# A change to a kernel

A Trainium2 kernel in raw Bass. Each change is traced through the code before it is run; then its result is given, and at the end why.

## The inputs

From the reference program:

~~~python
kernel_name = 'mk_cond_seq_d4_seqx_r4_55b397'
~~~

The reference program's inputs, by name, type and shape:

~~~text
x: float32 [2, 1024, 256]
cond_256: float32 [2, 64]
L0_cond_attn_gamma_w: float32 [256, 64]
L0_cond_attn_beta_w: float32 [256, 64]
L0_cond_W_q: float32 [256, 256]
L0_cond_W_k: float32 [256, 256]
L0_cond_W_v: float32 [256, 256]
L0_cond_W_o: float32 [256, 256]
L0_cond_attn_alpha_w: float32 [256, 64]
L0_cond_ffn_gamma_w: float32 [256, 64]
L0_cond_ffn_beta_w: float32 [256, 64]
L0_cond_gate_w: float32 [1024, 256]
L0_cond_hidden_w: float32 [1024, 256]
L0_cond_out_w: float32 [256, 1024]
L0_cond_out_b: float32 [256]
L0_cond_ffn_alpha_w: float32 [256, 64]
L1_cond_weight: float32 [256]
L1_cond_bias: float32 [256]
L1_cond_lin_w: float32 [256, 64]
L1_cond_lin_b: float32 [256]
L2_cond_norm_w: float32 [256, 64]
L2_cond_up_w: float32 [2048, 256]
L2_cond_down_w: float32 [256, 1024]
L3_cond_Wd: float32 [128, 256]
L3_cond_bd: float32 [128]
L3_cond_Wu: float32 [256, 128]
L3_cond_bu: float32 [256]
L3_cond_Wdd: float32 [32768, 64]
L3_cond_bdd: float32 [32768]
L3_cond_Wdu: float32 [32768, 64]
L3_cond_bdu: float32 [32768]
~~~

## The kernel

This version passes the check below. Parts that the changes do not touch are left out, as marked.

~~~python
from contextlib import ExitStack
import concourse.bass as bass
from concourse import mybir
F32 = mybir.dt.float32
F32R = mybir.dt.float32r
BF16 = mybir.dt.bfloat16
ALU = mybir.AluOpType
ACT = mybir.ActivationFunctionType
AX = mybir.AxisListType
B, S, D = 2, 1024, 256
T = B * S
P = 128
KD = D // P
CH = 512
NCH = T // CH
HEADS, HD = 16, 16
JH = 4
NQ = HEADS // JH
QUADS = B * NQ
NCOND = 64
HID = 1024
NJ = HID // P
BN = 128
KT = S // P
ROWS = 6 * HD
# ... lines 26 to 28 left out
MAXTILES = JH * KT * 2
RING = 3
UCOLS = (2 * KD * HID + NJ * D) // QUADS
HGROUPS = 16
GW = 4 * CH
# ... lines 34 to 37 left out
NORM = ("N1", "N2", "N3", "W W1", "W2", "W3", "S S1", "S2", "S3", "S4", "S5")
# ... lines 39 to 44 left out
def schedule():
# ... lines 46 to 50 left out
    def chain(c, begin, kinds, places):
        for group, at in zip(kinds, places):
            behind[min(begin + at, len(behind) - 1)] += [(kind, c) for kind in group.split()]
# ... lines 54 to 77 left out
def build(nc, x_in, cond_in, condw_in, vecs_in, w1_in, wo_in, ffn_in, up_in, down_in,
          hyp_in, wd_in, bdd_in, wu_in, bdu_in, ident_in, out):
    ctx = ExitStack()
    with ctx:
        origin = -(-nc.sbuf_base // 32) * 32
        cursor = [origin]
        def place(name, shape, dtype):
            size = 2 if dtype == BF16 else 4
            for n in shape[1:]:
                size *= n
            at = cursor[0]
            cursor[0] += -(-size // 32) * 32
            assert cursor[0] <= nc.sbuf_usable_end, (name, cursor[0])
            return nc.alloc_sbuf_tensor_at(name, list(shape), dtype, offset=at)
        def sem(name):
            return ctx.enter_context(nc.semaphore(name))
# ... lines 94 to 98 left out
        cv = place("cv", [P, 8, KD, B], F32)
        tar = place("tar", [P, KD, B], F32)
        ln_scale = place("ln_scale", [P, KD], F32)
        ln_bias = place("ln_bias", [P, KD, B], F32)
        norm_s = place("norm_s", [P, KD, B], F32)
        fa_bias = place("fa_bias", [P, KD, B], F32)
# ... lines 105 to 109 left out
        wd_hi = place("wd_hi", [P, B, KD, BN], F32R)
        wd_lo = place("wd_lo", [P, B, KD, BN], F32R)
        wu_hi = place("wu_hi", [P, B, D], F32R)
        wu_lo = place("wu_lo", [P, B, D], F32R)
        ffn_at = cursor[0]
        ffn_hi = place("ffn_hi", [P, QUADS * UCOLS], F32R)
        ffn_lo = place("ffn_lo", [P, QUADS * UCOLS], F32R)
# ... lines 117 to 124 left out
        v_all = place("v_all", [P, QUADS, KT, JH * HD], F32)
# ... lines 126 to 129 left out
        cond = place("cond", [NCOND, B], F32)
# ... lines 131 to 135 left out
        rstd1 = place("rstd1", [P, 2, CH], F32)
        xn1 = place("xn1", [P, 2, KD, CH], F32)
        hf1 = place("hf1", [P, 2, KD, CH], F32)
        parts = place("parts", [P, 2, 4, 3, CH], BF16)
        rem = place("rem", [P, 4, CH], F32)
        cursor[0] = block_at
        q_st = place("q_st", [P, RING, JH * S], BF16)
        k_st = place("k_st", [P, RING, JH * S], BF16)
        probs = place("probs", [P, 2, JH, CH], F32)
        av_sb = place("av_sb", [P, 2, CH], F32)
        v_aug = place("v_aug", [P, KT, JH, 2 * HD], F32)
        hyp_w = place("hyp_w", [P, 2, GW], F32)
# ... lines 148 to 153 stand in the diff
        max_rem = place("max_rem", [32, P], F32)
        hd = place("hd", [P, B, KD, BN], F32)
        hu = place("hu", [P, B, D], F32)
        wd_raw = place("wd_raw", [P, KD, BN], F32)
        bdd_raw = place("bdd_raw", [P, KD, BN], F32)
        wu_raw = place("wu_raw", [P, D], F32)
        bdu_raw = place("bdu_raw", [P, D], F32)
        cursor[0] = phase_at
        o_c = place("o_c", [P, KD, CH], F32)
        l_c = place("l_c", [P, KD, CH], F32)
        o4_hi = place("o4_hi", [P, KD, CH], F32R)
        o4_lo = place("o4_lo", [P, KD, CH], F32R)
# ... lines 166 to 176 left out
        gf = place("gf", [P, 2, CH], F32)
        g_hi = place("g_hi", [P, 3, CH], F32R)
        g_lo = place("g_lo", [P, 3, CH], F32R)
        ht = place("ht", [P, 2, HID], F32)
        amax = place("amax", [P, 4, 4], F32)
        qb = place("qb", [P, 2, HID], BF16)
        qt = place("qt", [P, NJ, P], BF16)
        ytok = place("ytok", [P, 2, D], F32)
        dnf = place("dnf", [P, CH], F32)
        dn_hi = place("dn_hi", [P, CH], F32R)
        dn_lo = place("dn_lo", [P, CH], F32R)
        osb = place("osb", [P, 2, CH], F32)
# ... lines 189 to 195 stand in the diff
        def three(pe, dst, pairs, start=True, stop=True):
            n = len(pairs)
            for i, (w_hi, w_lo, x_hi, x_lo) in enumerate(pairs):
                nc.tensor.matmul(dst, w_hi, x_hi, start=start and i == 0, stop=False)
                nc.tensor.matmul(dst, w_lo, x_hi, start=False, stop=False)
                last = nc.tensor.matmul(dst, w_hi, x_lo, start=False, stop=stop and i == n - 1)
            return last
        x_loaded = [sem(f"x_loaded{c}") for c in range(NCH)]
        cond_loaded, w1_loaded, down_loaded = sem("cond_loaded"), sem("w1_loaded"), sem("down_loaded")
        vecs_loaded, ident_loaded = sem("vecs_loaded"), sem("ident_loaded")
        const_set = sem("const_set")
        cond_ready, cv_done = sem("cond_ready"), sem("cv_done")
# ... lines 208 to 218 left out
        with nc.Block() as block:
            @block.sync
            def _(sp):
                x_v = x_in.rearrange("(k p) t -> p k t", p=P)
                sp.dma_start(x_t[:, :, cs(0)], x_v[:, :, cs(0)]).then_inc(x_loaded[0], 16)
# ... lines 224 to 227 left out
                for c in range(1, NCH):
                    sp.dma_start(x_t[:, :, cs(c)], x_v[:, :, cs(c)]).then_inc(x_loaded[c], 16)
# ... lines 230 to 232 left out
                for c in range(NCH):
                    for m in range(4):
                        sp.wait_ge(qk_lo, 4 * c + m + 1)
                        quad = (c // 2) * NQ + 2 * (m % 2)
                        dst = d_qk[m // 2, :, quad:quad + 2, :, (c % 2) * CH:(c % 2 + 1) * CH]
                        sp.dma_start(dst.rearrange("a i r t -> (i r) a t"),
# ... lines 239 to 244 left out
            def _(pool):
# ... lines 246 to 251 left out
                for c in range(NCH):
                    for k in range(KD):
                        pool.wait_ge(hf1_done, 2 * c + k + 1)
                        pool.wait_ge(h_hi_done, 2 * c + k + 1)
                        nc.gpsimd.tensor_tensor(h_lo[:, k, cs(c)], hf1[:, c % 2, k, :],
                                                h_hi[:, k, cs(c)].bitcast(F32),
# ... lines 258 to 268 left out
            def _(act):
                def square(c):
# ... lines 271 to 273 left out
                    nc.scalar.activation(sq1[:, c % 2], x_t[:, :, cs(c)],
# ... lines 275 to 282 left out
                for c in range(NCH):
# ... lines 284 to 289 left out
                    for k in range(KD):
                        b = c // 2
                        nc.scalar.activation(h_hi[:, k, cs(c)], xn1[:, c % 2, k, :], ACT.Identity,
# ... lines 293 to 313 left out
            def _(dve):
# ... lines 315 to 322 left out
                nc.vector.tensor_copy(cv[:].rearrange("p m k b -> p (m k b)"),
                                      ps[:, 7, 0:8 * KD * B]).then_inc(cv_done, 1)
                dve.wait_ge(cv_done, 1)
                sum_squares(1)
                for c in range(NCH):
                    b = c // 2
                    dve.wait_ge(std1_done, c + 1)
                    nc.vector.reciprocal(rstd1[:, c % 2], std1[:, c % 2]).then_inc(rstd1_done, 1)
# ... lines 331 to 333 left out
                    nc.vector.tensor_tensor(
                        xn1[:, c % 2], x_t[:, :, cs(c)],
                        rstd1[:, c % 2].unsqueeze(1).broadcast_to([P, KD, CH]),
# ... lines 337 to 346 left out
                def ternary():
# ... lines 348 to 355 left out
                    nc.vector.reciprocal(wmean[:, 2:3], wmean[:, 1:2]).then_inc(tern_step, 1)
# ... lines 357 to 365 left out
                for c in range(NCH):
# ... lines 367 to 372 left out
                    for h in range(2):
                        dve.wait_ge(v_ready, 2 * c + h + 1)
                        kt = (c % 2) * 4 + 2 * h
                        nc.vector.tensor_copy(
                            v_all[:, (c // 2) * NQ:(c // 2 + 1) * NQ, kt:kt + 2, :],
                            ps[:, 4 + h, :].rearrange("p (t q f) -> p q t f", t=2, q=NQ),
# ... lines 379 to 401 left out
            def _(pe):
                pe.wait_ge(cond_loaded, 32)
                for m in range(8):
                    for k in range(KD):
                        col = (m * KD + k) * B
                        last = nc.tensor.matmul(ps[:, 7, col:col + B],
# ... lines 408 to 416 left out
                for c in range(NCH):
                    pe.wait_ge(h_hi_done, 2 * c + 2)
                    pe.wait_ge(h_lo_done, 2 * c + 2)
                    for m in range(4):
# ... lines 421 to 424 left out
                        three(pe, ps[:, m, :], [
                            (w1_hi[:, k, m * P:(m + 1) * P], w1_lo[:, k, m * P:(m + 1) * P],
                             h_hi[:, k, cs(c)], h_lo[:, k, cs(c)]) for k in range(KD)
                        ]).then_inc(qk_ready, 1)
                    for t in range(CH // P):
                        if c >= 1 and t % 2 == 0:
                            pe.wait_ge(v_copied, 2 * (c - 1) + t // 2 + 1)
                        ts = slice(c * CH + t * P, c * CH + (t + 1) * P)
# ... lines 433 to 437 left out
                    if c == 1:
                        pe.wait_ge(wsum_done, 1)
                        nc.tensor.matmul(ps[:, 6, 0:1], mean_w[:], wmean[:, 0:1], start=True,
                                         stop=True).then_inc(wsum_ready, 1)
        stack_loaded, neg_loaded = sem("stack_loaded"), sem("neg_loaded")
        ones_set, v_ones_set = sem("ones_set"), sem("v_ones_set")
        hypc_zeroed, hypc_loaded = sem("hypc_zeroed"), sem("hypc_loaded")
        max_ready, max_done = sem("max_ready"), sem("max_done")
        neg_ready, neg_t_ready, neg_split = sem("neg_ready"), sem("neg_t_ready"), sem("neg_split")
        neg_zeroed = sem("neg_zeroed")
        st_ready = sem("st_ready")
        exp_done = sem("exp_done")
# ... lines 450 to 455 stand in the diff
        hyp_stored = [sem("hyp_stored0"), sem("hyp_stored1")]
        unit_loaded, unit_hi, unit_lo = sem("unit_loaded"), sem("unit_hi"), sem("unit_lo")
        gen_loaded, gen_base_loaded, gen_step = (sem("gen_loaded"), sem("gen_base_loaded"),
                                                 sem("gen_step"))
        CLOSE = STEPS - 4
        AHEAD = MAXTILES - CLOSE * 4
# ... lines 462 to 467 stand in the diff
            flat = buf[0:rows].rearrange("p r c -> p (r c)")
            return flat[:, bass.ds(slot * (JH * S) + at, width)]
        with nc.Block() as block:
            @block.sync
            def _(sp):
                def load_stack(quad, slot):
                    for t, (buf, which) in enumerate(((q_st, Q_PARTS), (k_st, K_PARTS))):
                        for g, part in enumerate(which):
                            src = d_qk[t, part].rearrange("i (p j) t -> i p (j t)", j=JH)
                            if isinstance(quad, int):
                                src = src[quad]
                            else:
                                src = src[bass.ds(quad, 1)].rearrange("i p f -> (i p) f")
                            flat = buf[HD * g:HD * (g + 1)].rearrange("p r c -> p (r c)")
                            dst = (flat[:, slot * JH * S:(slot + 1) * JH * S]
                                   if isinstance(slot, int)
                                   else flat[:, bass.ds(slot * (JH * S), JH * S)])
                            sp.dma_start(dst, src).then_inc(stack_loaded, 16)
                def load_neg(quad, slot):
                    for g in range(3):
                        flat = q_st[ROWS + g:ROWS + g + 1].rearrange("p r c -> p (r c)")
                        dst = (flat[:, slot * JH * S:(slot + 1) * JH * S] if isinstance(slot, int)
                               else flat[:, bass.ds(slot * (JH * S), JH * S)])
                        sp.dma_start(dst.rearrange("o (r q) -> o r q", q=P),
                                     max_parts[:, g, :]).then_inc(neg_loaded, 16)
                def load_group(group, gi):
                    src = (hyp_in[:, group * GW:(group + 1) * GW] if isinstance(group, int)
                           else hyp_in[:, bass.ds(group * GW, GW)])
                    sp.dma_start(hyp_w[:, gi], src).then_inc(hyp_loaded[gi], 16)
                def store_group(i, gi):
                    sp.wait_ge(hyp_out, 2 * i + gi + 2)
                    for j in range(4):
                        col = (2 * i + gi) * GW + j * CH
                        dst = (d_hyp[:, col:col + CH] if isinstance(i, int)
                               else d_hyp[:, bass.ds(col, CH)])
                        sp.dma_start(dst, hyp_sb[32 * j:32 * j + 2 * B, gi, :]).then_inc(
                            hyp_stored[gi], 16)
                def load_unit(i):
                    src = (ffn_in[:, i * UCOLS:(i + 1) * UCOLS] if isinstance(i, int)
                           else ffn_in[:, bass.ds(i * UCOLS, UCOLS)])
# ... lines 508 to 522 stand in the diff
                        load_group(2 * i + 2, 0)
                    store_group(i, 0)
                    store_av(i, 0)
                    sp.wait_ge(hyp_ready, 2 * i + 2)
                    if more:
                        load_group(2 * i + 3, 1)
                    store_group(i, 1)
                    if more:
                        sp.wait_ge(unit_lo, i + 1)
                        load_unit(i + 1)
                        sp.wait_ge(neg_split, 4 * i + 8)
                        load_neg(i + 1, (i + 1) % RING)
                    if refill:
                        sp.wait_ge(st_ready, (i + 1) * (2 * STEPS))
# ... lines 537 to 542 stand in the diff
                load_stack(0, 0)
                for gi in range(2):
                    load_group(gi, gi)
                load_unit(0)
                sp.wait_ge(hypc_zeroed, 1)
                sp.dma_start(hyp_c[0:NCOND, 0:B], cond_in).then_inc(hypc_loaded, 16)
                sp.dma_start(hyp_c[NCOND:P, B:2 * B], cond_in).then_inc(hypc_loaded, 16)
                for dst, src in ((wd_raw, wd_in), (bdd_raw, bdd_in), (wu_raw, wu_in),
                                 (bdu_raw, bdu_in)):
                    sp.dma_start(dst[:], src).then_inc(gen_base_loaded, 16)
                for quad in (1, 2):
                    sp.wait_ge(stack_loaded, quad * STACK_INC)
                    load_stack(quad, quad)
                sp.wait_ge(neg_split, 4)
                load_neg(0, 0)
                with sp.Fori(0, QUADS - RING) as i:
                    quad_moves(i, True, True)
                with sp.Fori(QUADS - RING, QUADS - 1) as i:
                    quad_moves(i, True, False)
                quad_moves(QUADS - 1, False, False)
                for gi in range(2):
                    sp.wait_ge(hyp_stored[gi], 16 + 64 * QUADS)
                half_w = HGROUPS * GW // 2
                for half in range(2):
                    for b in range(B):
                        row = d_hyp[half * B + b]
                        sp.dma_start(hd[:, b, half, :], row[0:half_w].rearrange(
# ... lines 570 to 577 stand in the diff
                pool.wait_ge(hypc_zeroed, 1)
                nc.gpsimd.memset(k_st[ROWS:P], 1.0).then_inc(ones_set, 1)
                pool.wait_ge(ones_set, 1)
                nc.gpsimd.memset(neg_max[:], 0.0).then_inc(neg_zeroed, 1)
                pool.wait_ge(neg_zeroed, 1)
                nc.gpsimd.memset(v_aug[:], 1.0).then_inc(v_ones_set, 1)
                pool.wait_ge(v_ones_set, 1)
                v_flat = v_all[:].rearrange("p i k f -> p (i k f)")
                with pool.Fori(0, QUADS) as i:
                    pool.wait_ge(av_done, i * STEPS + 2)
                    for k0, k1 in ((0, 2), (2, KT)):
                        src = v_flat[:, bass.ds(i * (KT * JH * HD) + k0 * JH * HD,
                                                (k1 - k0) * JH * HD)]
                        nc.gpsimd.tensor_copy(
                            v_aug[:, k0:k1, :, 0:HD],
                            src.rearrange("p (k j f) -> p k j f", k=k1 - k0, j=JH),
                        ).then_inc(v_staged, 1)
                    pool.wait_ge(unit_loaded, 16 * i + 16)
                    nc.gpsimd.tensor_copy(ffn_hi[:, bass.ds(i * UCOLS, UCOLS)],
                                          unit_raw[:]).then_inc(unit_hi, 1)
                    pool.wait_ge(unit_hi, i + 1)
                    nc.gpsimd.tensor_tensor(ffn_lo[:, bass.ds(i * UCOLS, UCOLS)], unit_raw[:],
                                            ffn_hi[:, bass.ds(i * UCOLS, UCOLS)].bitcast(F32),
                                            ALU.subtract).then_inc(unit_lo, 1)
            @block.scalar
            def _(act):
                def exponentials(i, s):
                    g = i * STEPS + s
                    act.wait_ge(av_done, g + 1)
                    for pair in range(2):
                        act.wait_ge(st_ready, 2 * g + pair + 1)
                        nc.scalar.activation(probs[:, s % 2, 2 * pair:2 * pair + 2, :],
                                             ps[:, ST_BANK + 2 * pair:ST_BANK + 2 * pair + 2, :],
# ... lines 611 to 617 stand in the diff
                    act.wait_ge(hyp_stored[gi], i * 64 + 16)
                    nc.scalar.copy(hyp_sb[:, gi, :], ps[:, HYP_BANK, :]).then_inc(hyp_out, 1)
                def quad_exps(i, last):
                    for s in range(STEPS):
                        if s + 1 < STEPS:
                            exponentials(i, s + 1)
                        elif not last:
                            exponentials(i + 1, 0)
                        if s % KT == KT - 1:
                            sums_out(i, s // KT)
                        if s - 2 in GEN:
                            generated_out(i, s // KT)
# ... lines 630 to 633 left out
                with act.Fori(0, QUADS - 1) as i:
                    quad_exps(i, False)
                quad_exps(QUADS - 1, True)
            @block.vector
            def _(dve):
                def maxima(quad, n0, n1):
                    for n in range(n0, n1):
                        dve.wait_ge(max_ready, quad * MAXTILES + n + 1)
                        nc.vector.reduce_max(tile_max[:, n:n + 1], ps[:, MAX_BANK + n % 2, :],
                                             AX.X).then_inc(max_done, 1)
                def close_maxima(quad, more):
                    dve.wait_ge(max_done, quad * MAXTILES + MAXTILES)
                    nc.vector.tensor_reduce(neg_max[:, 0:MAXTILES // 2],
                                            tile_max[:].rearrange("p (q h) -> p q h", h=2),
                                            axis=AX.X, op=ALU.max,
                                            negate=True).then_inc(neg_ready, 1)
                    if more:
                        dve.wait_ge(neg_ready, quad + 1)
                        maxima(quad + 1, 0, 2)
                    dve.wait_ge(neg_t_ready, quad + 1)
                    if not isinstance(quad, int) or quad > 0:
                        dve.wait_ge(neg_loaded, quad * 48)
                    neg_t = ps[0:32, HYP_BANK, 0:P]
                    for step, (dst, a, b) in enumerate((
                            (max_parts[:, 0], neg_t, None),
                            (max_rem[:], neg_t, max_parts[:, 0]),
                            (max_parts[:, 1], max_rem[:], None),
                            (max_parts[:, 2], max_rem[:], max_parts[:, 1]))):
                        if step:
                            dve.wait_ge(neg_split, quad * 4 + step)
                        if b is None:
                            nc.vector.tensor_copy(dst, a).then_inc(neg_split, 1)
                        else:
                            nc.vector.tensor_tensor(dst, a, b, ALU.subtract).then_inc(neg_split, 1)
                        if more:
# ... lines 669 to 682 stand in the diff
                jobs = []
                for b in range(B):
                    jobs.append((hd[:, b], bdd_raw[:], wd_raw[:], wd_hi[:, b], wd_lo[:, b]))
                    jobs.append((hu[:, b], bdu_raw[:], wu_raw[:], wu_hi[:, b], wu_lo[:, b]))
                for gen, bias, _, _, _ in jobs:
                    nc.vector.tensor_tensor(gen, gen, bias, ALU.add).then_inc(gen_step, 1)
                dve.wait_ge(gen_step, 4)
                for gen, _, base, _, _ in jobs:
                    nc.vector.scalar_tensor_tensor(gen, gen, 0.1, base, ALU.mult,
                                                   ALU.add).then_inc(gen_step, 1)
                dve.wait_ge(gen_step, 8)
                for gen, _, _, hi, _ in jobs:
                    nc.vector.tensor_copy(hi, gen).then_inc(gen_step, 1)
                dve.wait_ge(gen_step, 12)
# ... lines 697 to 702 stand in the diff
                    j, qt_, half = n // (2 * KT), n // 2 % KT, n % 2
                    if not isinstance(quad, int) or quad * MAXTILES + n >= 2:
                        pe.wait_ge(max_done, quad * MAXTILES + (n - 1))
                    nc.tensor.matmul(ps[:, MAX_BANK + n % 2, :],
                                     stack(q_st, slot, ROWS, j * S + qt_ * P, P),
                                     stack(k_st, slot, ROWS, j * S + half * CH, CH),
                                     start=True, stop=True).then_inc(max_ready, 1)
                def transpose_maxima(quad):
                    pe.wait_ge(neg_ready, quad + 1)
                    if not isinstance(quad, int) or quad > 0:
                        pe.wait_ge(hyp_out, 2 * quad + 1)
                    nc.tensor.transpose(ps[:, HYP_BANK, 0:P], neg_max[:],
                                        ident32[:]).then_inc(neg_t_ready, 1)
                def scores(i, slot, s, pair):
                    c, kt = s // KT, s % KT
                    pe.wait_ge(exp_done, (i * STEPS + s) * 2 + (pair + 1))
                    for j in (2 * pair, 2 * pair + 1):
                        last = nc.tensor.matmul(
                            ps[:, ST_BANK + j, :],
                            stack(k_st, slot, MROWS, j * S + kt * P, P),
                            stack(q_st, slot, MROWS, j * S + c * CH, CH),
                            start=True, stop=True)
                    last.then_inc(st_ready, 1)
                def values(i, s, half):
                    c, kt = s // KT, s % KT
                    cols = slice(half * CH // 2, (half + 1) * CH // 2)
                    whole = kt in (0, KT - 1)
                    if whole:
                        if half == 1:
                            return
                        cols = slice(0, CH)
                    if half == 0:
# ... lines 735 to 739 left out
                    for j in range(JH):
# ... lines 741 to 743 left out
                    if half == 1 or whole:
                        last.then_inc(av_done, 1)
                def generate(i, gi):
                    pe.wait_ge(hyp_loaded[gi], 16 * i + 16)
                    pe.wait_ge(hyp_out, 2 * i + (gi + 1))
                    if gi == 0:
                        pe.wait_ge(neg_split, 4 * i + 4)
                    for j in range(4):
                        last = nc.tensor.matmul(ps[32 * j:32 * j + 32, HYP_BANK, :], hyp_c[:],
                                                hyp_w[:, gi, j * CH:(j + 1) * CH],
                                                start=True, stop=True)
                    last.then_inc(hyp_ready, 1)
                def quad_products(i, tiles_of):
                    cur = i % RING
                    tiles = []
                    if tiles_of >= 1:
                        tiles += [(1, n) for n in range(AHEAD, MAXTILES)]
                    if tiles_of >= 2:
                        tiles += [(2, n) for n in range(AHEAD)]
# ... lines 763 to 784 left out
                for n in range(MAXTILES):
                    max_tile(0, 0, n)
                pe.wait_ge(stack_loaded, 2 * STACK_INC)
                for n in range(AHEAD):
                    max_tile(1, 1, n)
                    if n == 1:
                        transpose_maxima(0)
                pe.wait_ge(ones_set, 1)
                pe.wait_ge(neg_loaded, 48)
                pe.wait_ge(hypc_loaded, 32)
                for pair in range(2):
                    scores(0, 0, 0, pair)
                with pe.Fori(0, QUADS - 2) as i:
                    quad_products(i, 2)
# ... lines 799 to 805 stand in the diff
        std_done, rstd_done, scaled_done = sem("std_done"), sem("rstd_done"), sem("scaled_done")
        hf_done, n_hi_done, n_lo_done = sem("hf_done"), sem("n_hi_done"), sem("n_lo_done")
        g_ready, silu_done, gf_done = sem("g_ready"), sem("silu_done"), sem("gf_done")
        g_hi_done, g_lo_done, out_ready = sem("g_hi_done"), sem("g_lo_done"), sem("out_ready")
        y_out, x2_done, xc_done = sem("y_out"), sem("x2_done"), sem("xc_done")
        x3_done = sem("x3_done")
        u_ready, gelu_done, ht_done = sem("u_ready"), sem("gelu_done"), sem("ht_done")
        q_step, qb_done, t_ready = sem("q_step"), sem("qb_done"), sem("t_ready")
        qt_done, d_ready, y_done = sem("qt_done"), sem("d_ready"), sem("y_done")
        z_ready, x4_done, l1_ready = sem("z_ready"), sem("x4_done"), sem("l1_ready")
        dnf_done, dn_hi_done, dn_lo_done = sem("dnf_done"), sem("dn_hi_done"), sem("dn_lo_done")
        l2_ready, osb_done = sem("l2_ready"), sem("osb_done")
        out_stored = [sem("out_stored0"), sem("out_stored1")]
# ... lines 819 to 822 left out
        stat_n = nth(("S", "M", "V", "R"))
        root_n = nth(("S", "V", "R"))
        norm_n = nth(("S", "R"))
# ... lines 826 to 835 left out
        for st in steps:
            kind, c = st[0], st[1]
            tn = tile_no(c, st[2]) if kind in ("T", "D", "Z") else 0
            for f in range(KD if kind in ("W", "Y") else 1):
                root = root_n.get(st, 0) + 1
                free = {
                    "W": (x1_done, 2 * c + f + 1), "M": (xc_done, c + 1),
                    "S": (std_done, root), "V": (std_done, root), "R": (std_done, root),
# ... lines 844 to 851 left out
        def norm_read(n):
            kind, c = list(norm_n)[n]
            return (g_ready, NJ * (c + 1)) if kind == "S" else (u_ready, 2 * tile_no(c + 1, 0))
        def o4_read(n):
            kind, c = list(o4_n)[n]
            return (w_ready, 2 * c + 2) if kind == "N2" else (l1_ready, c + 1)
        def sq_read(n):
            st = list(root_n)[n]
            return (n_lo_done, 2 * norm_n[st] + 2) if st in norm_n else (sqs_done, stat_n[st] + 1)
        with nc.Block() as block:
            @block.sync
            def _(sp):
                def load_chunk(c):
                    if c:
# ... lines 866 to 875 stand in the diff
                        sp.wait_ge(up_lo_done, u - 1)
                    k, q = u // 4, u % 4
                    sp.dma_start(up_raw[:, u % 2], up_in[:, k, q * CH:(q + 1) * CH]).then_inc(
                        up_loaded[u % 2], 16)
                    if u == 3:
                        load_chunk(1)
                y_v = out.rearrange("(k p) t -> p k t", p=P)
                for st in steps:
                    if st[0] == "N3" and 1 <= st[1] < NCH - 1:
                        load_chunk(st[1] + 1)
                    if st[0] == "Y1":
                        c = st[1]
                        for f in range(KD):
                            sp.wait_ge(osb_done, 2 * c + f + 1)
                            sp.dma_start(y_v[:, f, cs(c)], osb[:, f]).then_inc(
# ... lines 891 to 905 left out
            def _(act):
                def square(st_next):
# ... lines 908 to 910 left out
                    nc.scalar.activation(sq[:], x_t[:, :, cs(st_next[1])],
# ... lines 912 to 917 left out
                for st in steps:
                    kind, c = st[0], st[1]
                    b = c // 2
                    if kind in ("N2", "X1"):
# ... lines 922 to 924 left out
                        if kind == "N2":
                            act.wait_ge(onorm_done, c + 1)
                            nc.scalar.copy(o4_hi[:], o_c[:]).then_inc(o4_hi_done, 1)
                        else:
                            act.wait_ge(x4_done, 4 * c + 4)
                            nc.scalar.copy(o4_hi[:], x_t[:, :, cs(c)]).then_inc(o4_hi_done, 1)
                    elif kind == "W2":
                        act.wait_ge(x1_done, 2 * c + 2)
                        square(("S", c))
# ... lines 934 to 962 left out
                    elif kind == "G":
                        n = NJ * c + st[2]
                        dst, src = free_act_sb(st)
                        act.wait_ge(g_ready, n + 1)
                        nc.scalar.activation(dst, src, ACT.Silu).then_inc(silu_done, 1)
# ... lines 968 to 983 left out
                    elif kind == "U":
                        n = 2 * tile_no(c, st[2]) + st[3]
                        dst, src = free_act_sb(st)
                        act.wait_ge(u_ready, n + 1)
                        nc.scalar.activation(dst, src, ACT.Gelu).then_inc(gelu_done, 1)
# ... lines 989 to 1010 left out
            def _(dve):
                def sum_squares(st_next):
                    dve.wait_ge(sq_done, root_n[st_next] + 1)
                    dve.wait_ge(stat_ready, stat_n[st_next]) if stat_n[st_next] else None
                    nc.vector.tensor_tensor(sqs[:], sq[:, 0], sq[:, 1],
                                            ALU.add).then_inc(sqs_done, 1)
                def scaled(stat, dst):
                    n = root_n[stat]
                    dve.wait_ge(rstd_done, n + 1)
                    nc.vector.tensor_tensor(dst, x_t[:, :, cs(stat[1])],
                                            std[:].unsqueeze(1).broadcast_to([P, KD, CH]),
                                            ALU.mult).then_inc(scaled_done, 1)
                    dve.wait_ge(scaled_done, n + 1)
                for st in steps:
                    kind, c = st[0], st[1]
# ... lines 1026 to 1034 stand in the diff
                        dve.wait_ge(onorm_done, c + 1)
                        dve.wait_ge(o4_hi_done, o4_n["N2", c] + 1)
                        nc.vector.tensor_tensor(o4_lo[:], o_c[:], o4_hi[:].bitcast(F32),
                                                ALU.subtract).then_inc(o4_lo_done, 1)
                    elif kind == "X2":
                        dve.wait_ge(o4_hi_done, o4_n["X1", c] + 1)
                        nc.vector.tensor_tensor(o4_lo[:], xc, o4_hi[:].bitcast(F32),
                                                ALU.subtract).then_inc(o4_lo_done, 1)
                    elif kind == "W1":
                        for f in range(KD):
                            dve.wait_ge(w_ready, 2 * c + f + 1)
                            nc.vector.scalar_tensor_tensor(
                                xc[:, f], ps[:, misc_bank(("W", c), f), :], cv[:, AA, f, b:b + 1],
                                xc[:, f], ALU.mult, ALU.add).then_inc(x1_done, 1)
                    elif kind == "W3":
                        sum_squares(("S", c))
# ... lines 1051 to 1054 left out
                    elif kind in ("S2", "V2", "R2"):
                        dve.wait_ge(std_done, root_n[kind[0], c] + 1)
                        nc.vector.reciprocal(std[:], std[:]).then_inc(rstd_done, 1)
                    elif kind == "M1":
                        dve.wait_ge(stat_ready, stat_n["M", c] + 1)
                        nc.vector.tensor_tensor(
                            xc, xc,
                            ps[:, misc_bank(("M", c)), :].unsqueeze(1).broadcast_to([P, KD, CH]),
# ... lines 1063 to 1118 left out
                    elif kind == "U":
# ... lines 1120 to 1123 left out
                        nc.vector.tensor_tensor(ht[:, t % 2, cs(jj)], act_sb[:, u],
                                                ps[:, 2 * u, :], ALU.mult).then_inc(ht_done, 1)
                    elif kind == "Q":
# ... lines 1127 to 1138 left out
                        nc.vector.reciprocal(a[:, 2:3], a[:, 1:2]).then_inc(q_step, 1)
# ... lines 1140 to 1180 left out
            def _(pe):
# ... lines 1182 to 1191 left out
                for st in steps:
                    kind, c = st[0], st[1]
                    b = c // 2
                    if kind == "W":
                        pe.wait_ge(o4_hi_done, o4_n["N2", c] + 1)
                        pe.wait_ge(o4_lo_done, o4_n["N2", c] + 1)
                        for f in range(KD):
                            fs = slice(f * P, (f + 1) * P)
# ... lines 1200 to 1202 left out
                    elif kind in ("S", "M", "V", "R"):
                        dst = take_misc(st)
                        pe.wait_ge(sqs_done, stat_n[st] + 1)
                        nc.tensor.matmul(dst, mean_w[:], sqs[:], start=True,
                                         stop=True).then_inc(stat_ready, 1)
                    elif kind == "G":
                        j = st[2]
                        banks = take_pair(st)
                        if j == 0:
                            pe.wait_ge(n_hi_done, 2 * norm_n["S", c] + 2)
                            pe.wait_ge(n_lo_done, 2 * norm_n["S", c] + 2)
                        n = norm_n["S", c] % 2
                        for which in range(2):
                            pairs = []
                            for k in range(KD):
                                at = k * 2 * HID + which * HID + j * P
                                pairs.append((ffn_hi[:, at:at + P], ffn_lo[:, at:at + P],
# ... lines 1220 to 1222 left out
                    elif kind == "O":
# ... lines 1224 to 1229 left out
                        for f in range(KD):
                            at = KD * 2 * HID + j * D + f * P
                            last = three(pe, ps[:, 4 + f, :], [
                                (ffn_hi[:, at:at + P], ffn_lo[:, at:at + P], g_hi[:, n % 3],
                                 g_lo[:, n % 3])], start=j == 0, stop=j == NJ - 1)
                        last.then_inc(out_ready, 1)
                    elif kind == "U":
# ... lines 1237 to 1243 left out
                        ts = slice(t * P, (t + 1) * P)
                        n = norm_n["R", c] % 2
                        for which in range(2):
                            us = slice(which * HID + jj * CH, which * HID + (jj + 1) * CH)
# ... lines 1248 to 1251 left out
                    elif kind == "T":
                        n = tile_no(c, st[2])
                        dst = take_misc(st).bitcast(BF16)
                        pe.wait_ge(qb_done, n + 1)
                        for j in range(NJ):
                            last = nc.tensor.transpose(dst[:, j * P:(j + 1) * P],
                                                       qb[:, n % 2, j * P:(j + 1) * P], ident16[:])
                        last.then_inc(t_ready, 1)
                    elif kind == "D":
                        n = tile_no(c, st[2])
                        dst = take_misc(st)
                        pe.wait_ge(qt_done, n + 1)
                        for j in range(NJ):
                            last = nc.tensor.matmul(dst[:, 0:D], qt[:, j], tern[:, j],
                                                    start=j == 0, stop=j == NJ - 1)
                        last.then_inc(d_ready, 1)
                    elif kind == "Z":
                        n = tile_no(c, st[2])
                        dst = take_misc(st)
                        pe.wait_ge(y_done, n + 1)
                        for k in range(KD):
                            last = nc.tensor.transpose(dst[:, k * P:(k + 1) * P],
# ... lines 1274 to 1276 left out
                    elif kind == "L":
                        dst = take_misc(st)
                        pe.wait_ge(o4_hi_done, o4_n["X1", c] + 1)
                        pe.wait_ge(o4_lo_done, o4_n["X1", c] + 1)
                        three(pe, dst, [(wd_hi[:, b, k], wd_lo[:, b, k], o4_hi[:, k], o4_lo[:, k])
                                        for k in range(KD)]).then_inc(l1_ready, 1)
                    elif kind == "Y":
                        pe.wait_ge(dn_lo_done, c + 1)
                        for f in range(KD):
                            fs = slice(f * P, (f + 1) * P)
# ... lines 1287 to 1289 left out
def laid_out(x, cond_256, L0_cond_attn_gamma_w, L0_cond_attn_beta_w, L0_cond_W_q, L0_cond_W_k,
# ... lines 1291 to 1298 left out
    def quads(w):
        return w.reshape(NQ, JH, HD, D).transpose(0, 2, 1, 3).reshape(D, D)
# ... lines 1301 to 1303 left out
    bd = np.concatenate([L3_cond_bd, np.zeros(D - BN, L3_cond_bd.dtype)])
# ... lines 1305 to 1307 left out
    wdd = L3_cond_Wdd.reshape(BN, 2, P, NCOND).transpose(1, 3, 2, 0)
    wdu = L3_cond_Wdu.reshape(D, 2, BN // 2, NCOND).transpose(1, 3, 2, 0)
    return {
# ... lines 1311 to 1322 left out
        "bdd": halves(L3_cond_bdd.reshape(BN, D).T),
        "wu": L3_cond_Wu.T,
        "bdu": L3_cond_bdu.reshape(D, BN).T,
        "ident": np.eye(P, dtype=np.float32),
    }
def kernel(**inputs):
# ... lines 1329 to 1333 left out
    for name, a in laid_out(**{k: np.asarray(v) for k, v in inputs.items()}).items():
        a = np.ascontiguousarray(a)
        arrays[f"in_{name}"] = a
        args.append(nc.dram_tensor(f"in_{name}", a.shape, mybir.dt.from_np(a.dtype),
                                   kind="ExternalInput").ap())
    y = nc.dram_tensor("out_y", (D, T), F32, kind="ExternalOutput").ap()
    build(nc, *args, y)
    r = run_bass_kernel_spmd(nc, [arrays], core_ids=[0])
    return np.ascontiguousarray(r.results[0]["out_y"].T).reshape(B, S, D)
~~~

## The check

Each version is built for the chip and then run in the instruction-level simulator with its race detector on. The run must end, and the outputs must be finite and agree with the reference within bounds. A version can fail by a data race, a semaphore race, a deadlock, NaN or inf, wrong values, a read of memory that it has not written, or a refusal by the build. The simulator fills memory that was never written with NaN and refuses most reads of bytes that still belong to an earlier tile. The race detector takes semaphore waits and drains, with what follows from them, as order. Queue order serves between TensorE's matmuls and transposes, except in the row-tile case below; on another engine it does not order a compute instruction's write after an earlier compute instruction's read, whatever the distance. It also counts as data races, when nothing orders them, two engines on one PSUM bank and 32-partition quadrant, reads included; two matmuls from different row tiles of one tiling mode into one bank and quadrant; and two Pool instructions in which different Q7 cores both read or both write the same 16 partitions, the cores being counted from each operand's start partition. A wait on an engine's compute instruction covers its earlier compute instructions. Most reads of SBUF or PSUM bytes last written under another tensor's name are refused, padding included.

## Change 1, to the kernel above

~~~diff
--- before.py
+++ after.py
@@ -148,6 +148,8 @@
         hyp_sb = place("hyp_sb", [P, 2, CH], F32)
         hyp_c = place("hyp_c", [P, 32], F32)
         unit_raw = place("unit_raw", [P, UCOLS], F32)
+        den = place("den", [P, JH * S // P], F32)
+        den_inv = place("den_inv", [P, JH * S // P], F32)
         tile_max = place("tile_max", [P, MAXTILES], F32)
         neg_max = place("neg_max", [P, P], F32)
         max_parts = place("max_parts", [32, 3, P], BF16)
@@ -189,7 +191,8 @@
         ps = ctx.enter_context(nc.psum_tensor("ps", [P, 8, CH], F32))
         d_qk = nc.dram_tensor("d_qk", (2, 3, QUADS, JH * HD, S), BF16).ap()
         d_o = nc.dram_tensor("d_o", (QUADS, JH * HD, S), F32).ap()
-        d_l = nc.dram_tensor("d_l", (QUADS, JH * HD, S), F32).ap()
+        d_l = nc.dram_tensor("d_l", (QUADS, JH, S), F32).ap()
+        d_r = nc.dram_tensor("d_r", (QUADS, JH, S), F32).ap()
         d_hyp = nc.dram_tensor("d_hyp", (2 * B, HGROUPS * GW), F32).ap()
         def cs(c):
             return slice(c * CH, (c + 1) * CH)
@@ -450,6 +453,8 @@
         av_done = sem("av_done")
         av_out = sem("av_out")
         av_stored = [sem("av_stored0"), sem("av_stored1")]
+        den_loaded, den_inverted, den_stored = (sem("den_loaded"), sem("den_inverted"),
+                                                sem("den_stored"))
         v_staged = sem("v_staged")
         hyp_loaded = [sem("hyp_loaded0"), sem("hyp_loaded1")]
         hyp_ready, hyp_out = sem("hyp_ready"), sem("hyp_out")
@@ -462,6 +467,7 @@
         GEN = (2, 9)
         ST_BANK, AV_BANK, HYP_BANK, MAX_BANK = 0, 4, 5, 6
         STACK_INC = 16 * 2 * len(Q_PARTS)
+        AV_INC = 16 * (JH + 1)
         def stack(buf, slot, rows, at, width):
             if isinstance(slot, int):
                 return buf[0:rows, slot, at:at + width]
@@ -508,15 +514,25 @@
                     sp.dma_start(unit_raw[:], src).then_inc(unit_loaded, 16)
                 def store_av(i, c):
                     sp.wait_ge(av_out, 2 * i + c + 2)
-                    for j in range(JH):
-                        for dram, row in ((d_o, 32 * j), (d_l, 32 * j + HD)):
-                            if isinstance(i, int):
-                                dst = dram[i, HD * j:HD * (j + 1), cs(c)]
-                            else:
-                                dst = dram[bass.ds(i, 1), HD * j:HD * (j + 1), cs(c)].rearrange(
-                                    "i p t -> (i p) t")
-                            sp.dma_start(dst, av_sb[row:row + HD, c, :]).then_inc(
-                                av_stored[c], 16)
+                    for dram, rows, row in [(d_l, JH, None)] + [(d_o, HD, j) for j in range(JH)]:
+                        at = slice(0, JH) if row is None else slice(HD * row, HD * (row + 1))
+                        src = (av_sb[HD:P:32, c, :] if row is None
+                               else av_sb[32 * row:32 * row + HD, c, :])
+                        if isinstance(i, int):
+                            dst = dram[i, at, cs(c)]
+                        else:
+                            dst = dram[bass.ds(i, 1), at, cs(c)].rearrange("i p t -> (i p) t")
+                        sp.dma_start(dst, src).then_inc(av_stored[c], 16)
+                def invert_denominators(i):
+                    for c in range(2):
+                        sp.wait_ge(av_stored[c], i * AV_INC + (16 + AV_INC))
+                    parts_of = [d[i:i + 1] if isinstance(i, int) else d[bass.ds(i, 1)]
+                                for d in (d_l, d_r)]
+                    src, dst = [d.rearrange("i j (a x) -> (i j a) x", x=JH * S // P)
+                                for d in parts_of]
+                    sp.dma_start(den[:], src).then_inc(den_loaded, 16)
+                    sp.wait_ge(den_inverted, i + 1)
+                    sp.dma_start(dst, den_inv[:]).then_inc(den_stored, 16)
                 def quad_moves(i, more, refill):
                     sp.wait_ge(hyp_ready, 2 * i + 1)
                     if more:
@@ -537,6 +553,7 @@
                         sp.wait_ge(stack_loaded, (i + 3) * STACK_INC)
                         load_stack(i + 3, i % RING)
                     store_av(i, 1)
+                    invert_denominators(i)
                 for s, base in ((av_stored[0], 16), (av_stored[1], 16),
                                 (hyp_stored[0], 16), (hyp_stored[1], 16)):
                     sp.sem_inc(s, base)
@@ -570,8 +587,7 @@
                             "(d n) -> d n", n=BN)).then_inc(gen_loaded, 16)
                         sp.dma_start(hu[64 * half:64 * half + 64, b, :], row[half_w:].rearrange(
                             "(n d) -> n d", d=D)).then_inc(gen_loaded, 16)
-                for c in range(2):
-                    sp.wait_ge(av_stored[c], 16 + 128 * QUADS)
+                sp.wait_ge(den_stored, 16 * QUADS)
             @block.gpsimd
             def _(pool):
                 nc.gpsimd.memset(hyp_c[:], 0.0).then_inc(hypc_zeroed, 1)
@@ -611,7 +627,7 @@
                                              ACT.Exp, scale=SCALE).then_inc(exp_done, 1)
                 def sums_out(i, c):
                     act.wait_ge(av_done, i * STEPS + (KT * (c + 1) + 2))
-                    act.wait_ge(av_stored[c], i * 128 + 16)
+                    act.wait_ge(av_stored[c], i * AV_INC + 16)
                     nc.scalar.copy(av_sb[:, c, :], ps[:, AV_BANK, :]).then_inc(av_out, 1)
                 def generated_out(i, gi):
                     act.wait_ge(hyp_ready, 2 * i + gi + 1)
@@ -669,14 +685,26 @@
                             maxima(quad + 1, 2 + step, 3 + step)
                     if more:
                         maxima(quad + 1, 6, AHEAD)
+                def invert(quad):
+                    dve.wait_ge(den_loaded, quad * 16 + 16)
+                    if not isinstance(quad, int) or quad > 0:
+                        dve.wait_ge(den_stored, quad * 16)
+                    nc.vector.reciprocal(den_inv[:], den[:]).then_inc(den_inverted, 1)
                 dve.wait_ge(neg_zeroed, 1)
                 maxima(0, 0, MAXTILES)
                 close_maxima(0, True)
-                with dve.Fori(1, QUADS - 1) as quad:
-                    maxima(quad, AHEAD, MAXTILES)
+                maxima(1, AHEAD, MAXTILES)
+                close_maxima(1, True)
+                with dve.Fori(2, QUADS - 1) as quad:
+                    maxima(quad, AHEAD, 2 * AHEAD)
+                    invert(quad - 2)
+                    maxima(quad, 2 * AHEAD, MAXTILES)
                     close_maxima(quad, True)
-                maxima(QUADS - 1, AHEAD, MAXTILES)
+                maxima(QUADS - 1, AHEAD, 2 * AHEAD)
+                invert(QUADS - 3)
+                maxima(QUADS - 1, 2 * AHEAD, MAXTILES)
                 close_maxima(QUADS - 1, False)
+                invert(QUADS - 2)
                 dve.wait_ge(gen_base_loaded, 64)
                 dve.wait_ge(gen_loaded, 16 * 4 * B)
                 step = 0
@@ -697,6 +725,7 @@
                 for gen, _, _, hi, lo in jobs:
                     nc.vector.tensor_tensor(lo, gen, hi.bitcast(F32),
                                             ALU.subtract).then_inc(gen_step, 1)
+                invert(QUADS - 1)
             @block.tensor
             def _(pe):
                 def max_tile(quad, slot, n):
@@ -799,7 +828,7 @@
                 quad_products(QUADS - 2, 1)
                 quad_products(QUADS - 1, 0)
         steps = schedule()
-        ol_loaded, linv_done, onorm_done = sem("ol_loaded"), sem("linv_done"), sem("onorm_done")
+        ol_loaded, onorm_done = sem("ol_loaded"), sem("onorm_done")
         o4_hi_done, o4_lo_done = sem("o4_hi_done"), sem("o4_lo_done")
         w_ready, x1_done = sem("w_ready"), sem("x1_done")
         sq_done, sqs_done, stat_ready = sem("sq_done"), sem("sqs_done"), sem("stat_ready")
@@ -866,10 +895,13 @@
                         sp.wait_ge(o4_lo_done, o4_n["N2", c - 1] + 1)
                     b, half = c // 2, c % 2
                     for k in range(KD):
-                        for dst, dram in ((o_c, d_o), (l_c, d_l)):
-                            rows = dram[b * NQ + 2 * k:b * NQ + 2 * k + 2, :, cs(half)]
-                            sp.dma_start(dst[:, k, :], rows.rearrange("i r t -> (i r) t")).then_inc(
-                                ol_loaded, 16)
+                        rows = d_o[b * NQ + 2 * k:b * NQ + 2 * k + 2, :, cs(half)]
+                        sp.dma_start(o_c[:, k, :], rows.rearrange("i r t -> (i r) t")).then_inc(
+                            ol_loaded, 16)
+                        for h in range(2 * JH):
+                            row = d_r[b * NQ + 2 * k + h // JH, h % JH:h % JH + 1, cs(half)]
+                            sp.dma_start(l_c[HD * h:HD * (h + 1), k, :],
+                                         row.broadcast_to([HD, CH])).then_inc(ol_loaded, 16)
                 load_chunk(0)
                 for u in range(8):
                     if u >= 2:
@@ -1026,9 +1058,7 @@
                     b = c // 2
                     xc = x_t[:, :, cs(c)]
                     if kind == "N1":
-                        dve.wait_ge(ol_loaded, 64 * c + 64)
-                        nc.vector.reciprocal(l_c[:], l_c[:]).then_inc(linv_done, 1)
-                        dve.wait_ge(linv_done, c + 1)
+                        dve.wait_ge(ol_loaded, 16 * KD * (1 + 2 * JH) * (c + 1))
                         nc.vector.tensor_tensor(o_c[:], o_c[:], l_c[:],
                                                 ALU.mult).then_inc(onorm_done, 1)
                     elif kind == "N3":
~~~

### Trace

1. The hunks, in order.
 - `den` and `den_inv` [P, 32] F32 are placed after `unit_raw`, 256 bytes more per partition.
 - `d_l` shrinks to (8, 4, 1024), and `d_r` is new with the same shape.
 - Semaphores `den_loaded`, `den_inverted` and `den_stored` are added.
 - `AV_INC` = 16 * 5 = 80.
 - `store_av` now sends five DMAs instead of eight. `invert_denominators` is new on SP.
 - `quad_moves` ends with `invert_denominators(i)`.
 - The SP tail waits on `den_stored` 128 instead of both `av_stored`.
 - `sums_out` uses `AV_INC`.
 - DVE gains `invert`, with calls spread over the maxima loop and one after the generator jobs.
 - `linv_done` goes. `load_chunk` reads `d_r` with a broadcast into `l_c`, and N1 loses its reciprocal.

2. Store counts. Each `store_av(i, c)` gives 5 * 16 = 80 on `av_stored[c]`, and the base is 16 from `sp.sem_inc(s, base)`. After quad 0 it stands at 96, after quad 3 at 336 and after quad 7 at 656. `invert_denominators` waits for `i * 80 + 96`: 96, 336, 656, each the full total. `sums_out` waits for `i * 80 + 16`: all stores of the previous quad. The increments agree with the waits.

3. Store contents. `av_sb[HD:P:32, c, :]` names partitions 16, 48, 80, 112, four rows, matching `dram[i, 0:4, cs(c)]`. The step is in dim 0, which the Trainium skill (DMA page) takes as the partition dimension. These rows are the first denominator row of each head: `v_aug` holds 1.0 in columns HD to 2*HD. `d_o` rows 16j to 16j+15 come from partitions 32j onwards, as before.

4. The round trip. `d_l[i]` is 4 * 1024 floats; with x = 32, a = 32, the view is 128 rows by 32, equal to `den`. Both halves have been waited in full before the read. `den` is reloaded for quad i+1 only after `den_inverted` reached i+1. `den_inv` is rewritten by `invert(quad)` after `den_stored` reached 16 * quad. SP stores it after `den_inverted`. Each `den_loaded` DMA has its own completed interval, so no count is met by mixed DMAs. Reads and rewrites are ordered here.

5. Is the middle of the DVE loop able to block SP and PE on each other? STEPS is left out; two query halves by KT = 8 give 16, so CLOSE = 12 and AHEAD = 64 - 48 = 16. For quad = 2, DVE reduces tiles 16 to 31 of quad 2 and then runs `invert(0)`. PE issues those tiles in `quad_products(1, 2)`, since `quad_products(i, 2)` lists `(1, n) for n in range(AHEAD, MAXTILES)`. SP reaches the load of `den` for quad 0 once `store_av(0, 1)` is finished. Before that it needs `neg_split` 8, from `close_maxima(1, True)`, already ahead of the loop, and `st_ready` 32, all of quad 0. None of these needs `invert(0)`. PE in quad 1 needs hyp group 2, neg rows for quad 1 and unit 1, all issued in `quad_moves(0)` before its new tail. The slack holds for the early and middle trips.

6. Quads 5 and 6. The Fori runs quad 2 to 6, so it inverts 0 to 4. Then `invert(5)` follows tiles 16 to 31 of quad 7, and `invert(6)` follows `close_maxima(7, False)`. SP in `quad_moves(6)` waits for `neg_split` 32, which that close supplies. The close needs `neg_loaded` 336, seven loads of 48, the last issued in `quad_moves(5)`. Its transpose needs `hyp_out` 15, from the generator copy of quad 6, whose store wait is covered by `quad_moves(5)`. Quads 5 and 6 drain without a cycle.

7. Quad 7, the last. After `invert(6)`, `den_inverted` is 7. DVE then executes, in order, `dve.wait_ge(gen_base_loaded, 64)` and `dve.wait_ge(gen_loaded, 16 * 4 * B)`, that is 128. Only after the generator jobs comes `invert(QUADS - 1)`, the eighth increment of `den_inverted`. The question is who raises `gen_loaded`, and when.

8. The SP stream reads `quad_moves(QUADS - 1, False, False)`, then the waits on `hyp_stored[gi]`, then the loops over half and b that issue `sp.dma_start(hd[...])` and `sp.dma_start(hu[...])` with `.then_inc(gen_loaded, 16)`. That is 2 * 2 * 2 = 8 DMAs of 16, exactly 128, so DVE needs every one of them. But `quad_moves(7, ...)` ends, unconditionally, with `invert_denominators(7)`. It issues the `den` load and then executes `sp.wait_ge(den_inverted, 8)`.

9. Could anything else supply either side? `den_inverted` is incremented only by the reciprocal in `invert`; there are exactly eight calls (0 to 4 in the loop, 5, 6, 7), and the eighth stands behind the wait for `gen_loaded` on DVE. The printed `gen_loaded` increments all stand behind the wait for `den_inverted` 8 on SP, and they already make the whole expected total. SP waits for DVE and DVE waits for SP. `gen_base_loaded` was issued early and does not matter. The cycle does not depend on timing.

10. Remaining places, briefly. In `load_chunk` each k issues 1 + 8 DMAs, 288 per chunk for KD = 2, and N1 waits for `16 * 2 * 9 * (c + 1)`, the same. Row h goes to partitions 16h to 16h+15, matching quad h // 4 and head h % 4. N1 then multiplies by the inverse, and no removed `linv_done` use is left in the printed lines. Reciprocal in F32 from SBUF to SBUF is legal on VectorE. The 256 bytes of growth are small. No refusal or race is visible ahead of the stall.

11. Weighing: the early traffic is ordered and its counts are right, but the end of the attention block holds a certain cycle. SP at `den_inverted` 8 precedes the `gen_loaded` DMAs, while DVE at `gen_loaded` 128 precedes the eighth inversion. The forecast is a run that never leaves this block.

Verdict before the run: it deadlocks (chance of passing: 3 in 100).

### Result

The version deadlocked.

~~~text
DeadlockException: Deadlock detected!
simulate(): machine quiescent with 17 timeline(s) still parked — deadlock:
  core 0 I-1279: parked on SemWait { wait: SyncWait { sync_type: semaphore, id: 156, ant_name: Some("den_inverted"), wait_mode: sem_ge_imm, wait_value: Some(8), wait_reg: None }, receive_overhead_ns: 0 }
  core 0 I-2420: parked on SemWait { wait: SyncWait { sync_type: semaphore, id: 168, ant_name: Some("gen_loaded"), wait_mode: sem_ge_imm, wait_value: Some(128), wait_reg: None }, receive_overhead_ns: 7 }
  core 0 I-4341: parked on SemWait { wait: SyncWait { sync_type: semaphore, id: 97, ant_name: Some("barrier_Pool_Activation_PE_DVE_SP_release"), wait_mode: sem_ge_imm, wait_value: Some(1), wait_reg: None }, receive_overhead_ns: 4 }
[cut]
~~~

## Trying a fix

Steps 7 to 9 found it: I-1279 on `den_inverted` 8 is SP in `invert_denominators(7)`, I-2420 on `gen_loaded` 128 is DVE ahead of `invert(QUADS - 1)`. The eighth inversion must precede the generator waits; the message is cut.

~~~diff
--- before.py
+++ after.py
@@ -706,4 +706,5 @@
                 close_maxima(QUADS - 1, False)
                 invert(QUADS - 2)
+                invert(QUADS - 1)
                 dve.wait_ge(gen_base_loaded, 64)
                 dve.wait_ge(gen_loaded, 16 * 4 * B)
@@ -726,5 +727,4 @@
                     nc.vector.tensor_tensor(lo, gen, hi.bitcast(F32),
                                             ALU.subtract).then_inc(gen_step, 1)
-                invert(QUADS - 1)
             @block.tensor
             def _(pe):
~~~

With the move, `invert(7)` needs only `den_loaded` 128 and `den_stored` 112, both supplied by SP before its wait for `den_inverted` 8. SP can then issue the eight `gen_loaded` DMAs. There are still eight inversions, and no space changes. The remaining risk is a fault hidden behind the deadlock, in the broadcast loads of `d_r` or the final normalisation; their printed counts and layout agree. Chance of passing: 88 in 100.

The patched version passed the check.

The pass confirms the cycle: both waits are still in the code, but `invert(7)` no longer stands behind the wait for `gen_loaded`, and the counts and the eight inversions are unchanged; the patched version was not run on a chip. The patch cures the fault. "The eighth inversion must precede the generator waits" is too strict: SP could instead issue the `hd` and `hu` loads before `invert_denominators(7)`.

## Why change 1 failed

The deciding rule is one of order: SP and DVE each come to their waits in program order, and two engines stop for good when each waits for an increment that stands behind the other's wait. Before the change, `quad_moves(QUADS - 1, False, False)` ended at `store_av(i, 1)` and asked DVE for no answer ahead of the generator loads. A chip would hang as well (not run); the Trainium skill on debugging hangs names an unsatisfiable set of semaphore waits as a usual cause.

The trace in hindsight. The forecast of a deadlock was right, and steps 7 to 9 decided it. One side remark holds for unit 1 only through Pool and SP. Step 5 says "PE in quad 1 needs hyp group 2, neg rows for quad 1 and unit 1"; the printed wait for a unit, `pool.wait_ge(unit_loaded, 16 * i + 16)`, is on Pool, and at i = 1 it stands after the `v_staged` copies of quad 1. The outcome does not rest on it. Step 5 takes STEPS = 16 from a left-out line, as it says. The patched version keeps inversions 0 to 6 where they were, as well as the counts and the broadcast loads, so its pass settles the questions of steps 2 to 6 and 10 for the simulator.

To carry over. When a change adds a round trip between two engines, trace every call of it, the first and the last included: check that the issuing engine does not wait for an answer which the other engine gives only after something queued behind that wait.
